# A change to a kernel

A Trainium2 kernel in Tile. Each change is traced through the code before it is run; then its result is given, and at the end why.

## The kernel

This version passes the check below. Parts that the changes do not touch are left out, as marked.

~~~python
import math
from contextlib import ExitStack
import concourse.bass as bass
import concourse.tile as tile
from concourse import mybir
from concourse._compat import with_exitstack
from concourse.masks import make_identity
F32 = mybir.dt.float32
BF16 = mybir.dt.bfloat16
AF = mybir.ActivationFunctionType
ALU = mybir.AluOpType
AX = mybir.AxisListType
P = 128
NB = 32
S = 64
D = 256
L = 1601
H = 16
NT = NB * S // P
E = 8
DI = 96
FF = 682
NF = 6
HID = 1024
# ... lines 25 to 28 left out
      "dw0", "dw1", "dw2", "dw3"]
BQ, BK, BV, BQ2, BK2, BV2, GC, GG, GF, DWB, DW = range(11)
R_XB, R_BO, R_BO2, R_PWB, R_EB, R_SL, R_END = 0, 256, 512, 768, 1024, 1032, 1048
@with_exitstack
def perceiver_kernel(ctx: ExitStack, tc: tile.TileContext, a: dict, out: bass.AP):
    nc = tc.nc
    PSUM = bass.MemoryType.PSUM
    const = ctx.enter_context(tc.tile_pool(name="const", bufs=1))
# ... lines 37 to 51 stand in the diff
        return x
    def load_ctx(b):
        t = big.tile([P, 2, L], F32, tag="ctxT", name=f"ctxT_{b}", bufs=2)
        nc.sync.dma_start(t, a["ctxT"][b].rearrange("(c p) l -> p c l", p=P))
        return t
    chv = const.tile([P, 2, len(CH)], F32, name="chv")
    nc.scalar.dma_start(chv, a["chv"])
    rows = const.tile([P, R_END], F32, name="rows")
# ... lines 60 to 76 left out
    nc.vector.tensor_scalar(mask2q, mask2, 0.25, None, ALU.mult)
    dist = const.tile([P, S], F32, name="dist")
    for hb in range(2):
        nc.gpsimd.iota(dist[hb * S:(hb + 1) * S, :], pattern=[[1, S]], base=0, channel_multiplier=-1,
                       allow_small_or_imprecise_dtypes=True)
    albi = const.tile([P, H, S], F32, name="albi")
    nc.vector.tensor_tensor(albi, rows[:, R_SL:R_SL + H].unsqueeze(2).to_broadcast([P, H, S]),
                            dist.unsqueeze(1).to_broadcast([P, H, S]), ALU.mult)
    gains = const.tile([P, 2, 3], F32, name="gains")
    nc.vector.tensor_scalar(gains, chv[:, :, GC:GC + 3], 1.0, 16.0, ALU.add, ALU.mult)
# ... lines 87 to 90 left out
    logits = const.tile([P, NT, E], F32, name="logits")
# ... lines 92 to 94 left out
    ypad = const.tile([P, 2, 2, S + 3], F32, name="ypad")
    nc.gpsimd.memset(ypad, 0.0)
    def layernorm(x, name):
        st = small.tile([P, 6], F32, tag="bnst", name=f"st_{name}")
        nc.vector.bn_stats(st, x)
        mv = small.tile([P, 2], F32, tag="bnmv", name=f"mv_{name}")
        nc.vector.bn_aggr(mv, st)
        ve = small.tile([P, 1], F32, tag="ve", name=f"ve_{name}")
# ... lines 103 to 109 stand in the diff
        sq = work.tile([P, D], F32, tag="sq", name=f"sq_{name}", bufs=1)
        ss = small.tile([P, 1], F32, tag="ss", name=f"ss_{name}")
        nc.scalar.activation(sq, x, AF.Square, accum_out=ss)
        sm = small.tile([P, 1], F32, tag="sm", name=f"sm_{name}")
# ... lines 114 to 138 stand in the diff
    def silu_mul(m, u, v, th):
        nc.scalar.activation(th, u, AF.Tanh, scale=0.5)
        nc.vector.scalar_tensor_tensor(th, th, 1.0, u, ALU.add, ALU.mult)
        nc.vector.scalar_tensor_tensor(m, th, 0.5, v, ALU.mult, ALU.mult)
    def layer0(ti, x, ctxs):
        csum = small.tile([P, 2, 2], F32, tag="csum", name=f"csum_{ti}")
        for b in range(2):
# ... lines 146 to 157 stand in the diff
        for c in range(2):
            nc.tensor.matmul(o, lhsT=mT[:, c].rearrange("p b s -> p (b s)"), rhs=w_xat[:, 2 + c, :],
# ... lines 160 to 167 stand in the diff
            for oc in range(2):
                mm2(o[:, oc, :], lambda c: w[:, c, oc * P:(oc + 1) * P], lambda c: xT[:, c, :])
# ... lines 170 to 184 stand in the diff
                for c in range(2):
                    nc.tensor.matmul(v_ps[h * S:(h + 1) * S, b, :], lhsT=xT[:, c, b * S:(b + 1) * S],
                                     rhs=w_v[:, c, :].rearrange("p (a h d) -> p h a d", h=2, d=16)[:, h],
                                     start=(c == 0), stop=(c == 1))
# ... lines 189 to 213 stand in the diff
                for i in range(4):
                    hp = 4 * oc + i
# ... lines 216 to 231 stand in the diff
        u_ps = mm_tile([P, 2, P], f"su_{ti}")
        v_ps = mm_tile([P, 2, P], f"sv_{ti}")
        for o, w in ((u_ps, w_s1), (v_ps, w_s3)):
# ... lines 235 to 246 stand in the diff
        used = [0]
        def tile_(shape, name):
            if math.prod(shape[1:]) <= 64:
                return small.tile(shape, F32, tag=f"r_{name}", name=f"r_{name}", bufs=1)
            n = math.prod(shape[1:])
            t = arena[:, used[0]:used[0] + n]
            used[0] += n
            dims = dict(zip("abc", shape[1:]))
            return t.rearrange(f"p ({' '.join(dims)}) -> p {' '.join(dims)}", **dims)
        mx = tile_([P, NT], "rmx")
        nc.vector.tensor_reduce(mx, logits, AX.X, ALU.max)
        sc = tile_([P, NT, E], "rsc")
        nc.vector.tensor_tensor(sc, logits, mx.unsqueeze(2).to_broadcast([P, NT, E]), ALU.subtract)
        nc.scalar.activation(sc, sc, AF.Exp)
        sm = tile_([P, NT], "rsm")
        nc.vector.tensor_reduce(sm, sc, AX.X, ALU.add)
        nc.vector.reciprocal(sm, sm)
        nc.vector.tensor_tensor(sc, sc, sm.unsqueeze(2).to_broadcast([P, NT, E]), ALU.mult)
        sb = tile_([P, NT, E], "rsb")
        nc.vector.tensor_tensor(sb, sc, rows[:, R_EB:R_EB + E].unsqueeze(1).to_broadcast([P, NT, E]), ALU.add)
        def ranks(v, n, name, kept=None):
            vi = v.unsqueeze(3).to_broadcast([P, NT, n, n])
            vj = v.unsqueeze(2).to_broadcast([P, NT, n, n])
            gt = work.tile([P, NT, n, n], F32, tag="w4k", name=f"gt_{name}", bufs=3)
            nc.vector.tensor_tensor(gt, vj, vi, ALU.is_gt)
            ge = work.tile([P, NT, n, n], F32, tag="w4k", name=f"ge_{name}", bufs=3)
            nc.vector.tensor_tensor(ge, vj, vi, ALU.is_ge)
            nc.vector.tensor_tensor(ge, ge, gt, ALU.subtract)
            low = lower[:, 0:n, 0:n].unsqueeze(1).to_broadcast([P, NT, n, n])
            nc.vector.tensor_tensor(ge, ge, low, ALU.mult)
            nc.vector.tensor_tensor(gt, gt, ge, ALU.add)
            if kept is not None:
                nc.vector.tensor_tensor(gt, gt, kept.unsqueeze(2).to_broadcast([P, NT, n, n]), ALU.mult)
            rk = tile_([P, NT, n], f"rk{n}")
# ... lines 281 to 286 left out
        gs = tile_([P, NT, 4], "rgs")
        nc.vector.tensor_reduce(gs, sb.rearrange("p t (g j) -> p t g j", j=2), AX.X, ALU.add)
        rk = ranks(gs, 4, "g")
        keep = tile_([P, NT, 4, 2], "keep")
        nc.vector.tensor_scalar(keep, rk.unsqueeze(3).to_broadcast([P, NT, 4, 2]), 2.0, None, ALU.is_lt)
        keep = keep.rearrange("p t g j -> p t (g j)")
        rk = ranks(sb, E, "e", keep)
        sel = tile_([P, 2, NT, E], "sel")
        for j in range(2):
            nc.vector.scalar_tensor_tensor(sel[:, j], rk, float(j), keep, ALU.is_equal, ALU.mult)
        wt = tile_([P, 2, NT], "wt")
        wse = tile_([P, 2, NT, E], "wse")
# ... lines 299 to 304 stand in the diff
        nc.tensor.matmul(c_ps, lhsT=ones, rhs=cnt, start=True, stop=True)
        call = tile_([P, E], "call")
        nc.vector.tensor_copy(call, c_ps)
        ends = tile_([P, E], "ends")
        nc.vector.tensor_tensor_scan(ends, ones[:, 0:E], call, 0.0, ALU.mult, ALU.add)
        begs = tile_([P, E], "begs")
        nc.vector.tensor_tensor(begs, ends, call, ALU.subtract)
        ridx = tile_([P, 2, NT], "ridx")
        nc.gpsimd.iota(ridx, pattern=[[1, 2], [2 * P, NT]], base=0, channel_multiplier=2,
                       allow_small_or_imprecise_dtypes=True)
        rb = ridx.rearrange("p j t -> p (j t)").unsqueeze(2).to_broadcast([P, 2 * NT, E])
        own = tile_([P, 2 * NT, E], "own")
        past = tile_([P, 2 * NT, E], "past")
# ... lines 318 to 363 stand in the diff
        nc.tensor.transpose(t[:, 0, :E * E], hsb, ident[:E * E, :E * E])
        hT = work.tile([P, E * E], F32, tag="rsb1", name="r_hT", bufs=1)
# ... lines 366 to 378 stand in the diff
        qbd = work.tile([P, 2, 2, 2, S], F32, tag="qbd", name=f"qbd_{ti}", bufs=1)
        for oc in range(2):
            for b in range(2):
# ... lines 382 to 388 stand in the diff
            for kc in range(4):
# ... lines 390 to 439 stand in the diff
                        for g in range(4):
                            t = tp_tile(f"tps_{ti}_{b}_{oc}_{i}_{g}")
                            if g < 3:
                                for j in range(4):
                                    k0 = (4 * g + j) * P
                                    nc.tensor.transpose(t[:, j, :], ss[i][:, k0:k0 + P], ident)
                                if g == 0:
                                    nc.vector.tensor_copy(pt[:, 4 * g:4 * g + 4, :], t)
                                else:
                                    nc.scalar.copy(pt[:, 4 * g:4 * g + 4, :], t)
# ... lines 450 to 455 stand in the diff
                        for i in pair:
# ... lines 457 to 462 stand in the diff
                nc.vector.tensor_copy(rsb, rs.unsqueeze(2).to_broadcast([P, 4, 32]))
                t = tp_tile(f"tpr_{ti}_{b}_{oc}")
                nc.tensor.transpose(t[:, 0, :], rsb.rearrange("p i r -> p (i r)"), ident)
                rm = work.tile([P, 2, S], F32, tag="rm", name=f"rm_{ti}_{b}_{oc}", bufs=1)
                nc.vector.tensor_tensor(rm, t[:, 0, :].rearrange("p (h q) -> p h q", h=2),
                                        mask2.unsqueeze(2).to_broadcast([P, 2, S]), ALU.mult)
# ... lines 469 to 514 stand in the diff
        nc.vector.memset(cc.rearrange("p a c (b s) -> p (a c b) s", b=2)[:, :, 0:1], 0.0)
# ... lines 516 to 539 stand in the diff
        x = new_x(f"x5_{ti}")
        nc.vector.tensor_tensor(x, o, xy, ALU.add)
        return x
    def quantised(v, n, tmp, sw, name):
        am = small.tile([P, 1], F32, tag="am", name=f"am_{name}")
        nc.vector.tensor_reduce(am, v, AX.X, ALU.max, apply_absolute_value=True)
        nc.vector.tensor_scalar(am, am, 1e-5, None, ALU.max)
        s = small.tile([P, 1], F32, tag="qs", name=f"qs_{name}")
        nc.vector.reciprocal(s, am)
        nc.vector.tensor_scalar(s, s, 127.0, None, ALU.mult)
        nc.vector.tensor_scalar(tmp, v, s, 127.0, ALU.mult, ALU.min)
        nc.vector.tensor_scalar(tmp, tmp, -128.0, MAGIC, ALU.max, ALU.add)
        tag, bufs = ("g2k", 5) if n == HID else ("qT", 2)
        q = work.tile([P, n], BF16, tag=tag, name=f"q_{name}", bufs=bufs)
# ... lines 554 to 560 stand in the diff
        nc.scalar.copy(qT, t[:, :n // P, :])
        return qT, d
# ... lines 563 to 584 stand in the diff
    w_xat = load_w("L0_xattn_WT", D, 4)
    w_q = load_w("L0_attn_WqT", D)
    w_k = load_w("L0_attn_WkT", D)
    w_v = load_w("L0_attn_WvT", D)
    w_o = load_w("L0_attn_WoT", D)
    w_gate = load_w("L0_ffn_w_gateT", E)
    w_s1 = load_w("L0_ffn_sw1T", D)
    w_s3 = load_w("L0_ffn_sw3T", D)
# ... lines 593 to 598 left out
    w_hg = const.tile([P, 2, 2 * DI], F32, name="w_hg")
    nc.gpsimd.dma_start(w_hg, a["L1_attn_w_hg"].rearrange("(c h) d e -> (h d) c e", c=2))
    w_go = const.tile([DI, 4, 64], F32, name="w_go")
    nc.gpsimd.dma_start(w_go, a["L1_attn_w_out"].rearrange("h e o -> e h o"))
    w_fg = const.tile([P, 2, NF * P], F32, name="w_fg")
    w_fv = const.tile([P, 2, NF * P], F32, name="w_fv")
    for w, name in ((w_fg, "L1_attn_w_gate"), (w_fv, "L1_attn_w_value")):
        nc.gpsimd.memset(w[:, :, FF:], 0.0)
        nc.gpsimd.dma_start(w[:, :, :FF], a[name].rearrange("(c p) f -> p c f", p=P))
    w_fo = const.tile([P, NF, D], F32, name="w_fo")
    nc.gpsimd.memset(w_fo[:, NF - 1, :], 0.0)
    nc.gpsimd.dma_start(w_fo[:, 0:NF - 1, :], a["L1_attn_w_ff_out"][0:(NF - 1) * P, :].rearrange("(f p) o -> p f o", p=P))
    nc.gpsimd.dma_start(w_fo[0:FF - (NF - 1) * P, NF - 1, :], a["L1_attn_w_ff_out"][(NF - 1) * P:FF, :])
    def ternary(name, chunks, cols):
        src = a[name].rearrange("(h c p) o -> h p c o", h=2, p=P)
        half = chunks // 2
        raw, part = [], small.tile([P, 2], F32, tag="csum", name=f"part_{name}")
        for h in range(2):
            t = work.tile([P, half * cols], F32, tag="w4k", name=f"raw_{name}_{h}", bufs=3)
            nc.gpsimd.dma_start(t.rearrange("p (c o) -> p c o", o=cols), src[h])
            nc.vector.tensor_reduce(part[:, h:h + 1], t, AX.X, ALU.add, apply_absolute_value=True)
            raw.append(t)
        t = mm_tile([P, 2], f"sum_{name}")
        nc.tensor.matmul(t, lhsT=ones, rhs=part, start=True, stop=True)
        s = small.tile([P, 1], F32, tag="qs", name=f"s_{name}")
        nc.vector.tensor_reduce(s, t, AX.X, ALU.add)
        nc.vector.tensor_scalar(s, s, 1.0 / (P * chunks * cols), 1e-5, ALU.mult, ALU.max)
        r = small.tile([P, 1], F32, tag="qd", name=f"r_{name}")
        nc.vector.reciprocal(r, s)
        q = const.tile([P, chunks, cols], BF16, name=f"wq_{name}")
        for h, t in enumerate(raw):
            nc.vector.tensor_scalar(t, t, r, 1.0, ALU.mult, ALU.min)
            nc.vector.tensor_scalar(t, t, -1.0, MAGIC, ALU.max, ALU.add)
            nc.vector.tensor_scalar(q[:, half * h:half * (h + 1), :].rearrange("p c o -> p (c o)"), t, -MAGIC, None,
                                    ALU.add)
        sw = const.tile([P, 1], F32, name=f"sw_{name}")
        nc.vector.tensor_scalar(sw, s, 1.0 / 127.0, None, ALU.mult)
# ... lines 636 to 652 stand in the diff
    def t(v):
        return np.ascontiguousarray(v.T)
    a = {
        "x": np.ascontiguousarray(g["x"].reshape(NB * S, D)),
        "ctxT": np.ascontiguousarray(g["ctx_1024"].transpose(0, 2, 1)),
        "L0_xattn_WT": t(g["L0_xattn_W"]),
    }
# ... lines 660 to 665 left out
    for name in ("w1", "w2", "w3"):
# ... lines 667 to 673 left out
def kernel(**inputs):
    import concourse.bacc as bacc
    from concourse.bass_utils import run_bass_kernel_spmd
    nc = bacc.Bacc("TRN2", target_bir_lowering=False, num_devices=1)
    arrays = _layout(inputs)
    aps = {k: nc.dram_tensor(k, v.shape, mybir.dt.from_np(v.dtype), kind="ExternalInput").ap()
           for k, v in arrays.items()}
    out = nc.dram_tensor("out", (NB * S, D), F32, kind="ExternalOutput").ap()
# ... lines 682 to 684 left out
    return r.results[0]["out"].reshape(NB, S, D)
~~~

## The check

Each version is built for the chip and then run in the instruction-level simulator with its race detector on. The run must end, and the outputs must be finite and agree with the reference within bounds. A version can fail by a data race, a semaphore race, a deadlock, NaN or inf, wrong values, a read of memory that it has not written, or a refusal by the build. The simulator fills memory that was never written with NaN and refuses most reads of bytes that still belong to an earlier tile. Tile gives a tile its slot at its first write; tiles of one tag take their slots in the order in which the code first writes them, while other ready work may be reordered; a deadlock over slots is found when the kernel is built.

## Change 1, to the kernel above

~~~diff
--- before.py
+++ after.py
@@ -37,15 +37,18 @@
     big = ctx.enter_context(tc.tile_pool(name="big", bufs=1))
     work = ctx.enter_context(tc.tile_pool(name="work", bufs=2))
     small = ctx.enter_context(tc.tile_pool(name="small", bufs=3))
-    ps_sc = ctx.enter_context(tc.tile_pool(name="ps_sc", bufs=2, space=PSUM))
+    ps_sc = ctx.enter_context(tc.tile_pool(name="ps_sc", bufs=3, space=PSUM))
     ps_tp = ctx.enter_context(tc.tile_pool(name="ps_tp", bufs=2, space=PSUM))
+    ps_o = ctx.enter_context(tc.tile_pool(name="ps_o", bufs=1, space=PSUM))
     ps_mm = ctx.enter_context(tc.tile_pool(name="ps_mm", bufs=2, space=PSUM))
-    def sc_tile(name):
-        return ps_sc.tile([P, 2, 512], F32, tag="sc", name=name)
+    def sc_tile(shape, name):
+        return ps_sc.tile(shape, F32, tag="sc", name=name)
     def tp_tile(name):
         return ps_tp.tile([P, 4, P], F32, tag="tp", name=name)
-    def mm_tile(shape, name):
-        return ps_mm.tile(shape, F32, tag="mm", name=name)
+    def o_tile(shape, name):
+        return ps_o.tile(shape, F32, tag="o", name=name)
+    def mm_tile(shape, name, dtype=F32):
+        return ps_mm.tile(shape, dtype, tag="mm", name=name)
     def load_x(ti):
         x = work.tile([P, D], F32, tag="x", name=f"x_{ti}")
         nc.sync.dma_start(x, a["x"][ti * P:(ti + 1) * P, :])
@@ -103,7 +106,7 @@
         nc.vector.tensor_scalar(ve, mv[:, 1:2], 1e-5, None, ALU.add)
         rstd = small.tile([P, 1], F32, tag="rstd", name=f"rstd_{name}")
         nc.gpsimd.tensor_tensor(rstd, ve, mhalf, ALU.pow)
-        xn = work.tile([P, D], F32, tag="xn", name=f"xn_{name}", bufs=3)
+        xn = work.tile([P, D], F32, tag="xn", name=f"xn_{name}")
         nc.vector.tensor_scalar(xn, x, mv[:, 0:1], rstd, ALU.subtract, ALU.mult)
         return xn
     def rms_scaled(x, name):
@@ -114,25 +117,25 @@
         nc.vector.tensor_scalar(sm, ss, 1e-24, None, ALU.max)
         rn = small.tile([P, 1], F32, tag="rn", name=f"rn_{name}")
         nc.gpsimd.tensor_tensor(rn, sm, mhalf, ALU.pow)
-        xs = work.tile([P, D], F32, tag="xn", name=f"xs_{name}", bufs=3)
+        xs = work.tile([P, D], F32, tag="xn", name=f"xs_{name}")
         nc.vector.tensor_scalar(xs, x, rn, None, ALU.mult)
         return xs
     def transposed_ps(x, name):
-        t = tp_tile(f"tp_{name}")
+        t = mm_tile([P, 2, P], f"tp_{name}")
         for c in range(2):
             nc.tensor.transpose(t[:, c, :], x[:, c * P:(c + 1) * P], ident)
         return t
     def transposed(x, name):
         t = transposed_ps(x, name)
         xT = work.tile([P, 2, P], F32, tag="xT", name=f"xT_{name}", bufs=2)
-        nc.scalar.copy(xT, t[:, 0:2, :])
+        nc.scalar.copy(xT, t)
         return xT
-    def plus_row(x, r, name):
-        t = work.tile([P, D], F32, tag="xb", name=f"xb_{name}", bufs=2)
+    def plus_row(x, r, name, tag="xb"):
+        t = work.tile([P, D], F32, tag=tag, name=f"xb_{name}", bufs=1)
         nc.gpsimd.tensor_tensor(t, x, rows[:, r:r + D], ALU.add)
         return t
     def new_x(name):
-        return work.tile([P, D], F32, tag="xnew", name=name, bufs=4)
+        return work.tile([P, D], F32, tag="xnew", name=name, bufs=3)
     def mm2(o, lhsT, rhs):
         for c in range(2):
             nc.tensor.matmul(o, lhsT=lhsT(c), rhs=rhs(c), start=(c == 0), stop=(c == 1))
@@ -146,12 +149,16 @@
             for c in range(2):
                 junk = big.tile([P, L], F32, tag="S", name=f"junk_{ti}_{b}_{c}", bufs=NS)
                 nc.scalar.activation(junk, ctxs[b][:, c, :], AF.Copy, accum_out=csum[:, c, b:b + 1])
+                yield
         mT = work.tile([P, 2, 2, S], F32, tag="qT", name=f"mT_{ti}")
         nc.vector.tensor_scalar(mT.rearrange("p c b s -> p (c b) s"),
                                 csum.rearrange("p c b -> p (c b)").unsqueeze(2).to_broadcast([P, 4, S]),
                                 1.0 / L, None, ALU.mult)
-        xT = transposed(layernorm(x, f"a{ti}"), f"a{ti}")
+        xn = layernorm(x, f"a{ti}")
         xb = plus_row(x, R_XB, f"a{ti}")
+        yield
+        xT = transposed(xn, f"a{ti}")
+        yield
         o = mm_tile([P, D], f"xat_{ti}")
         for c in range(2):
             nc.tensor.matmul(o, lhsT=xT[:, c, :], rhs=w_xat[:, c, :], start=(c == 0), stop=False)
@@ -160,8 +167,11 @@
                              start=False, stop=(c == 1))
         x = new_x(f"x1_{ti}")
         nc.vector.tensor_tensor(x, o, xb, ALU.add)
-        xT = transposed(layernorm(x, f"b{ti}"), f"b{ti}")
+        xn = layernorm(x, f"b{ti}")
         xb = plus_row(x, R_BO, f"b{ti}")
+        yield
+        xT = transposed(xn, f"b{ti}")
+        yield
         q_ps = mm_tile([P, 2, P], f"q0_{ti}")
         k_ps = mm_tile([P, 2, P], f"k0_{ti}")
         for o, w in ((q_ps, w_q), (k_ps, w_k)):
@@ -170,15 +180,25 @@
         qT = work.tile([P, 2, P], F32, tag="qT", name=f"qT_{ti}")
         for oc in range(2):
             nc.vector.tensor_scalar(qT[:, oc, :], q_ps[:, oc, :], chv[:, oc, BQ:BQ + 1], 0.25, ALU.add, ALU.mult)
-        s_ps = sc_tile(f"s0_{ti}")
+        kbds = {}
         for oc in range(2):
             for b in range(2):
                 kbd = work.tile([P, 8, S], F32, tag="g2k", name=f"kbd_{ti}_{oc}_{b}", bufs=5)
                 nc.vector.scalar_tensor_tensor(
                     kbd, k_ps[:, oc, b * S:(b + 1) * S].unsqueeze(1).to_broadcast([P, 8, S]),
                     chv[:, oc, BK:BK + 1], mask8.unsqueeze(2).to_broadcast([P, 8, S]), ALU.add, ALU.mult)
-                nc.tensor.matmul(s_ps[b * S:(b + 1) * S, oc, :], lhsT=qT[:, oc, b * S:(b + 1) * S],
-                                 rhs=kbd.rearrange("p h k -> p (h k)"), start=True, stop=True)
+                kbds[oc, b] = kbd.rearrange("p h k -> p (h k)")
+        yield
+        s = work.tile([P, H, S], F32, tag="w4k", name=f"s_{ti}", bufs=3)
+        for oc in range(2):
+            s_ps = mm_tile([P, 512], f"s0_{ti}_{oc}")
+            for b in range(2):
+                nc.tensor.matmul(s_ps[b * S:(b + 1) * S, :], lhsT=qT[:, oc, b * S:(b + 1) * S],
+                                 rhs=kbds[oc, b], start=True, stop=True)
+            r = slice(8 * oc, 8 * oc + 8)
+            nc.vector.tensor_tensor(s[:, r, :].rearrange("p h k -> p (h k)"), s_ps,
+                                    albi[:, r, :].rearrange("p h k -> p (h k)"), ALU.add)
+            yield
         v_ps = mm_tile([P, 2, P], f"v0_{ti}")
         for b in range(2):
             for h in range(2):
@@ -189,25 +209,27 @@
         for h in range(2):
             nc.scalar.copy(vbd[h * S:(h + 1) * S, :, :, h, :],
                            v_ps[h * S:(h + 1) * S].rearrange("p b (a d) -> p b a d", d=16))
-        s = work.tile([P, H, S], F32, tag="w4k", name=f"s_{ti}", bufs=3)
-        nc.vector.tensor_tensor(s.rearrange("p h k -> p (h k)"), s_ps.rearrange("p a n -> p (a n)"),
-                                albi.rearrange("p h k -> p (h k)"), ALU.add)
+        yield
         mx = small.tile([P, H], F32, tag="mx0", name=f"mx0_{ti}")
         nc.vector.tensor_reduce(mx, s, AX.X, ALU.max)
-        nc.vector.tensor_tensor(s, s, mx.unsqueeze(2).to_broadcast([P, H, S]), ALU.subtract)
+        nc.gpsimd.tensor_tensor(s, s, mx.unsqueeze(2).to_broadcast([P, H, S]), ALU.subtract)
+        yield
         nc.scalar.activation(s, s, AF.Exp)
+        yield
         sm = small.tile([P, H], F32, tag="sm0", name=f"sm0_{ti}")
         nc.vector.tensor_reduce(sm, s, AX.X, ALU.add)
         rs = small.tile([P, H], F32, tag="rs0", name=f"rs0_{ti}")
         nc.vector.reciprocal(rs, sm)
         nc.gpsimd.tensor_tensor(s, s, rs.unsqueeze(2).to_broadcast([P, H, S]), ALU.mult)
+        yield
         pT = work.tile([P, 8, P], F32, tag="w4k", name=f"pT_{ti}", bufs=3)
         for g in range(2):
-            t = tp_tile(f"tpp_{ti}_{g}")
+            t = mm_tile([P, 4, P], f"tpp_{ti}_{g}")
             for j in range(4):
                 hp = 4 * g + j
                 nc.tensor.transpose(t[:, j, :], s[:, 2 * hp:2 * hp + 2, :].rearrange("p h k -> p (h k)"), ident)
             nc.scalar.copy(pT[:, 4 * g:4 * g + 4, :], t)
+            yield
         o_ps = mm_tile([P, 2, P], f"o0_{ti}")
         for oc in range(2):
             for b in range(2):
@@ -216,16 +238,20 @@
                     nc.tensor.matmul(o_ps[32 * i:32 * i + 32, oc, b * S:(b + 1) * S],
                                      lhsT=vbd[:, b, hp].rearrange("p h d -> p (h d)"),
                                      rhs=pT[:, hp, b * S:(b + 1) * S], start=True, stop=True)
-        oT = work.tile([P, 2, P], F32, tag="oT", name=f"oT_{ti}")
+        oT = work.tile([P, 2, P], F32, tag="oT", name=f"oT_{ti}", bufs=1)
         for oc in range(2):
             nc.scalar.activation(oT[:, oc, :], o_ps[:, oc, :], AF.Identity, bias=chv[:, oc, BV:BV + 1])
+        yield
         o = mm_tile([P, D], f"wo_{ti}")
         mm2(o, lambda c: oT[:, c, :], lambda c: w_o[:, c, :])
         x = new_x(f"x2_{ti}")
         nc.vector.tensor_tensor(x, o, xb, ALU.add)
-        xT = transposed(layernorm(x, f"c{ti}"), f"c{ti}")
+        xn = layernorm(x, f"c{ti}")
+        yield
+        xT = transposed(xn, f"c{ti}")
         if ti == 0:
             nc.vector.tensor_copy(xf8T, xT[:, :, 0:E])
+        yield
         g_ps = mm_tile([P, E], f"lg_{ti}")
         mm2(g_ps, lambda c: xT[:, c, :], lambda c: w_gate[:, c, :])
         nc.vector.tensor_copy(logits[:, ti, :], g_ps)
@@ -235,12 +261,14 @@
             for oc in range(2):
                 mm2(o[:, oc, :], lambda c: w[:, c, oc * P:(oc + 1) * P], lambda c: xT[:, c, :])
         th = work.tile([P, 2, P], F32, tag="qT", name=f"th_{ti}")
-        m = work.tile([P, 2, P], F32, tag="oT", name=f"m0_{ti}")
+        m = work.tile([P, 2, P], F32, tag="oT", name=f"m0_{ti}", bufs=1)
         silu_mul(m, u_ps, v_ps, th)
+        yield
         o = mm_tile([P, D], f"so_{ti}")
         mm2(o, lambda c: m[:, c, :], lambda c: w_s2[:, c, :])
-        x3 = work.tile([P, D], F32, tag="x3", name=f"x3_{ti}")
+        x3 = work.tile([P, D], F32, tag="x3", name=f"x3_{ti}", bufs=1)
         nc.vector.tensor_tensor(x3, o, x, ALU.add)
+        yield
         return x3
     def routed(x):
         arena = big.tile([P, L], F32, tag="S", name="arena", bufs=NS)
@@ -299,6 +327,7 @@
         nc.vector.tensor_tensor(wse.rearrange("p j t e -> p j (t e)"), sel.rearrange("p j t e -> p j (t e)"),
                                 sc.rearrange("p t e -> p (t e)").unsqueeze(1).to_broadcast([P, 2, NT * E]), ALU.mult)
         nc.vector.tensor_reduce(wt, wse, AX.X, ALU.add)
+        yield
         cnt = tile_([P, E], "cnt")
         nc.vector.tensor_reduce(cnt, sel.rearrange("p j t e -> p e (j t)"), AX.X, ALU.add)
         c_ps = mm_tile([P, E], "cnt_ps")
@@ -318,46 +347,49 @@
         nc.vector.tensor_tensor(own, rb, begs.unsqueeze(1).to_broadcast([P, 2 * NT, E]), ALU.is_ge)
         nc.vector.tensor_tensor(past, rb, ends.unsqueeze(1).to_broadcast([P, 2 * NT, E]), ALU.is_ge)
         nc.vector.tensor_tensor(own, own, past, ALU.subtract)
+        yield
         z = work.tile([P, 2, E, E, E], F32, tag="w4k", name="r_z", bufs=3)
         nc.vector.memset(z, 0.0)
         for e in range(E):
             nc.vector.tensor_copy(z[:, :, e, e, :], xf8T)
-        a_ps = mm_tile([E * E, D], "a_ps")
+        a_ps = o_tile([E * E, D], "a_ps")
         for e in range(E):
-            w13 = work.tile([P, 2, D], F32, tag="g2k", name=f"w13_{e}", bufs=5)
+            w13 = big.tile([P, 2, D], F32, tag="v", name=f"w13_{e}", bufs=3)
             for h, name in enumerate(("w1", "w3")):
                 nc.sync.dma_start(w13[:, :, h * P:(h + 1) * P], a[name][e].rearrange("(c p) f -> p c f", p=P))
             for c in range(2):
                 nc.tensor.matmul(a_ps, lhsT=z[:, c, e].rearrange("p f t -> p (f t)"), rhs=w13[:, c, :],
                                  start=(e == 0 and c == 0), stop=(e == E - 1 and c == 1))
-        asb = work.tile([E * E, D], F32, tag="xn", name="asb", bufs=3)
+        asb = big.tile([E * E, D], F32, tag="S", name="asb", bufs=NS)
         nc.scalar.copy(asb, a_ps)
-        h_ps = mm_tile([E * E, P], "h_ps")
+        h_ps = o_tile([E * E, P], "h_ps")
         selr = sel.rearrange("p j t e -> p (j t) e")
         wtr = wt.rearrange("p j t -> p (j t)")
         n4 = 2 * NT // 4
         for g in range(n4):
             r = slice(4 * g, 4 * g + 4)
-            oh = work.tile([P, 4, E, E], F32, tag="qT", name=f"oh_{g}")
+            four = big.tile([P, 4, D], F32, tag="kt512", name=f"four_{g}", bufs=3)
+            oh = four[:, 0].rearrange("p (r e t) -> p r e t", r=4, e=E)
+            ohw = four[:, 1].rearrange("p (r k) -> p r k", r=4)
             nc.vector.tensor_tensor(oh, own[:, r, :].unsqueeze(3).to_broadcast([P, 4, E, E]),
                                     selr[:, r, :].unsqueeze(2).to_broadcast([P, 4, E, E]), ALU.mult)
-            ohw = work.tile([P, 4, E * E], F32, tag="oT", name=f"ohw_{g}")
             nc.vector.tensor_tensor(ohw, oh.rearrange("p r e t -> p r (e t)"),
                                     wtr[:, r].unsqueeze(2).to_broadcast([P, 4, E * E]), ALU.mult)
             t = tp_tile(f"tpo_{g}")
             for k in range(4):
                 nc.tensor.transpose(t[:E * E, k, :], ohw[:, k, :], ident)
-            ohT = work.tile([E * E, 4, P], F32, tag="g2k", name=f"ohT_{g}", bufs=5)
+            ohT = big.tile([E * E, 4, P], F32, tag="pt", name=f"ohT_{g}", bufs=NPT)
             nc.scalar.copy(ohT, t[:E * E])
-            g_ps = sc_tile(f"gps_{g}").rearrange("p a (r n) -> p (a r) n", n=D)
-            for k in range(4):
-                nc.tensor.matmul(g_ps[:, k, :], lhsT=ohT[:, k, :], rhs=asb, start=True, stop=True)
-            th = work.tile([P, 4, P], F32, tag="g2k", name=f"rth_{g}", bufs=5)
-            hr = work.tile([P, 4, P], F32, tag="g2k", name=f"rhr_{g}", bufs=5)
-            silu_mul(hr, g_ps[:, :, 0:P], g_ps[:, :, P:D], th)
-            for k in range(4):
-                nc.tensor.matmul(h_ps, lhsT=oh[:, k].rearrange("p e t -> p (e t)"), rhs=hr[:, k, :],
-                                 start=(g == 0 and k == 0), stop=(g == n4 - 1 and k == 3))
+            for k2 in range(0, 4, 2):
+                g_ps = sc_tile([P, 2, D], f"gps_{g}_{k2}")
+                for k in range(2):
+                    nc.tensor.matmul(g_ps[:, k, :], lhsT=ohT[:, k2 + k, :], rhs=asb, start=True, stop=True)
+                th, hr = (four[:, j].rearrange("p (k f) -> p k f", k=2) for j in (2, 3))
+                silu_mul(hr, g_ps[:, :, 0:P], g_ps[:, :, P:D], th)
+                for k in range(2):
+                    nc.tensor.matmul(h_ps, lhsT=oh[:, k2 + k].rearrange("p e t -> p (e t)"), rhs=hr[:, k, :],
+                                     start=(g == 0 and k2 + k == 0), stop=(g == n4 - 1 and k2 + k == 3))
+            yield
         hsb = work.tile([E * E, P], F32, tag="rm", name="hsb", bufs=1)
         nc.scalar.copy(hsb, h_ps)
         t = tp_tile("tph")
@@ -366,13 +398,15 @@
         nc.scalar.copy(hT, t[:, 0, :E * E])
         o = mm_tile([E, D], "r_ps")
         for e in range(E):
-            w2 = work.tile([P, D], F32, tag="xn", name=f"w2_{e}", bufs=3)
+            w2 = big.tile([P, D], F32, tag="v", name=f"w2_{e}", bufs=3)
             nc.sync.dma_start(w2, a["w2"][e])
             nc.tensor.matmul(o, lhsT=hT[:, e * E:(e + 1) * E], rhs=w2, start=(e == 0), stop=(e == E - 1))
         nc.vector.tensor_tensor(x[0:E, :], x[0:E, :], o, ALU.add)
-    def cross_attention(ti, x, ctxs):
-        xT = transposed(layernorm(x, f"d{ti}"), f"d{ti}")
-        xb = plus_row(x, R_BO2, f"d{ti}")
+        yield
+    def cross_attention(ti, x, ctxs, freed):
+        xn = layernorm(x, f"d{ti}")
+        xb = plus_row(x, R_BO2, f"d{ti}", "xb1")
+        xT = transposed(xn, f"d{ti}")
         q_ps = mm_tile([P, 2, P], f"q1_{ti}")
         for oc in range(2):
             mm2(q_ps[:, oc, :], lambda c: w_q2[:, c, oc * P:(oc + 1) * P], lambda c: xT[:, c, :])
@@ -382,7 +416,7 @@
                 nc.vector.scalar_tensor_tensor(
                     qbd[:, oc, b], q_ps[:, oc, b * S:(b + 1) * S].unsqueeze(1).to_broadcast([P, 2, S]),
                     chv[:, oc, BQ2:BQ2 + 1], mask2q.unsqueeze(2).to_broadcast([P, 2, S]), ALU.add, ALU.mult)
-        oT = work.tile([P, 2, P], F32, tag="oT", name=f"oT1_{ti}")
+        oT = work.tile([P, 2, P], F32, tag="oT1", name=f"oT1_{ti}", bufs=1)
         for b in range(2):
             cT = ctxs[b]
             kts, vs = [], []
@@ -390,50 +424,52 @@
                 n = min(512, L - 512 * kc)
                 kt = big.tile([P, 2, n], F32, tag=f"kt{n}", name=f"kt_{ti}_{b}_{kc}", bufs=3 if n == 512 else 1)
                 for oc in range(2):
-                    o = mm_tile([P, 512], f"kps_{ti}_{b}_{kc}_{oc}")
+                    o = sc_tile([P, 512], f"kps_{ti}_{b}_{kc}_{oc}")
                     mm2(o[:, :n], lambda c: w_k2[:, c, oc * P:(oc + 1) * P],
                         lambda c: cT[:, c, 512 * kc:512 * kc + n])
                     nc.scalar.activation(kt[:, oc, :], o[:, :n], AF.Identity, bias=chv[:, oc, BK2:BK2 + 1])
+                    yield
                 kts.append(kt)
             for vg in range(3):
                 v = big.tile([P, 4, D], F32, tag="v", name=f"v_{ti}_{b}_{vg}", bufs=3)
                 for j in range(0, 4, 2):
-                    o = mm_tile([P, 2, D], f"vps_{ti}_{b}_{vg}_{j}")
+                    o = sc_tile([P, 2, D], f"vps_{ti}_{b}_{vg}_{j}")
                     for jj in range(2):
                         k0 = (4 * vg + j + jj) * P
                         mm2(o[:, jj, :], lambda c: cT[:, c, k0:k0 + P], lambda c: w_v2[:, c, :])
                     nc.vector.tensor_copy(v[:, j:j + 2, :], o)
+                    yield
                 vs.append(v)
             v = big.tile([TAIL, 1, D], F32, tag="vtail", name=f"v_{ti}_{b}_3")
-            o = mm_tile([TAIL, D], f"vps_{ti}_{b}_3")
+            o = sc_tile([TAIL, D], f"vps_{ti}_{b}_3")
             mm2(o, lambda c: cT[:, c, L - TAIL:L], lambda c: w_v2[:, c, :])
             nc.vector.tensor_copy(v[:, 0, :], o)
             vs.append(v)
+            freed(b)
+            yield
             for oc in range(2):
-                mx = small.tile([P, 4, 2], F32, tag="mx1", name=f"mx1_{ti}_{b}_{oc}")
+                mx = small.tile([P, 4, 4], F32, tag="mx1", name=f"mx1_{ti}_{b}_{oc}")
                 nmx = small.tile([P, 4], F32, tag="nmx", name=f"nmx_{ti}_{b}_{oc}")
                 sums = small.tile([P, 4], F32, tag="sums", name=f"sums_{ti}_{b}_{oc}")
-                o_ps = mm_tile([P, P], f"o1_{ti}_{b}_{oc}")
+                o_ps = o_tile([P, P], f"o1_{ti}_{b}_{oc}")
                 for ip in range(0, 4, 2):
                     pair = (ip, ip + 1)
                     ss = {i: big.tile([P, L], F32, tag="S", name=f"S_{ti}_{b}_{oc}_{i}", bufs=NS) for i in pair}
-                    for g in range(2):
-                        n = min(1024, L - 1024 * g)
-                        pss = {i: sc_tile(f"s1_{ti}_{b}_{oc}_{i}_{g}") for i in pair}
-                        for j in range(2):
-                            w = min(512, n - 512 * j)
-                            for i in pair:
-                                r = slice(32 * i, 32 * i + 32)
-                                nc.tensor.matmul(pss[i][:, j, :w], lhsT=qbd[r, oc, b].rearrange("p h q -> p (h q)"),
-                                                 rhs=kts[2 * g + j][r, oc, :w], start=True, stop=True)
+                    for kc in range(4):
+                        n = min(512, L - 512 * kc)
                         for i in pair:
-                            nc.vector.tensor_scalar(ss[i][:, 1024 * g:1024 * g + n],
-                                                    pss[i].rearrange("p a n -> p (a n)")[:, :n], 1.0, None,
-                                                    ALU.mult, ALU.max, accum_out=mx[:, i, g:g + 1])
+                            r = slice(32 * i, 32 * i + 32)
+                            s_ps = sc_tile([P, 512], f"s1_{ti}_{b}_{oc}_{i}_{kc}")
+                            nc.tensor.matmul(s_ps[:, :n], lhsT=qbd[r, oc, b].rearrange("p h q -> p (h q)"),
+                                             rhs=kts[kc][r, oc, :], start=True, stop=True)
+                            nc.vector.tensor_scalar(ss[i][:, 512 * kc:512 * kc + n], s_ps[:, :n], 1.0, None,
+                                                    ALU.mult, ALU.max, accum_out=mx[:, i, kc:kc + 1])
+                        yield
                     nc.vector.tensor_reduce(nmx[:, ip:ip + 2], mx[:, ip:ip + 2, :], AX.X, ALU.max, negate=True)
                     for i in pair:
                         nc.scalar.activation(ss[i], ss[i], AF.Exp, bias=nmx[:, i:i + 1],
                                              accum_out=sums[:, i:i + 1])
+                    yield
                     pts = {}
                     for i in pair:
                         pt = big.tile([P, NK, P], F32, tag="pt", name=f"pt_{ti}_{b}_{oc}_{i}", bufs=NPT)
@@ -450,6 +486,8 @@
                             else:
                                 nc.tensor.transpose(t[:TAIL, 0, :], ss[i][:, L - TAIL:L], ident)
                                 nc.vector.tensor_copy(pt[:TAIL, NK - 1, :], t[:TAIL, 0, :])
+                            if g % 2:
+                                yield
                         pts[i] = pt
                     for k in range(NK):
                         kr = P if k < NK - 1 else TAIL
@@ -457,6 +495,7 @@
                             c0 = oc * P + 32 * i
                             nc.tensor.matmul(o_ps[32 * i:32 * i + 32, :], lhsT=vs[k // 4][:kr, k % 4, c0:c0 + 32],
                                              rhs=pts[i][:kr, k, :], start=(k == 0), stop=(k == NK - 1))
+                    yield
                 rs = small.tile([P, 4], F32, tag="rs1", name=f"rs1_{ti}_{b}_{oc}")
                 nc.vector.reciprocal(rs, sums)
                 rsb = work.tile([P, 4, 32], F32, tag="rsb1", name=f"rsb_{ti}_{b}_{oc}", bufs=1)
@@ -469,46 +508,56 @@
                 nc.vector.tensor_tensor(rm, rm, o_ps.rearrange("p (h q) -> p h q", h=2), ALU.mult)
                 nc.vector.scalar_tensor_tensor(oT[:, oc, b * S:(b + 1) * S], rm[:, 0, :], chv[:, oc, BV2:BV2 + 1],
                                                rm[:, 1, :], ALU.add, ALU.add)
+                yield
         o = mm_tile([P, D], f"wo1_{ti}")
         mm2(o, lambda c: oT[:, c, :], lambda c: w_o2[:, c, :])
-        x = new_x(f"x4_{ti}")
+        x = work.tile([P, D], F32, tag="x4", name=f"x4_{ti}", bufs=1)
         nc.vector.tensor_tensor(x, o, xb, ALU.add)
         return x
     def recurrent(ti, x):
         y = layernorm(x, f"e{ti}")
-        t = transposed_ps(rms_scaled(y, f"e{ti}"), f"e{ti}")
+        yb = plus_row(y, R_PWB, f"e{ti}")
+        xs = rms_scaled(y, f"e{ti}")
+        yield
+        t = transposed_ps(xs, f"e{ti}")
         cT = work.tile([P, 2, 2, S], F32, tag="sq", name=f"cT_{ti}", bufs=1)
         for c in range(2):
             nc.scalar.activation(ypad[:, c, :, 3:], t[:, c, :].rearrange("p (b s) -> p b s", b=2), AF.Copy,
                                  scale=gains[:, c, 0:1])
+        for c in range(2):
             nc.vector.tensor_scalar(cT[:, c], ypad[:, c, :, 3:], chv[:, c, DW + 3:DW + 4], chv[:, c, DWB:DWB + 1],
                                     ALU.mult, ALU.add)
             for k in range(3):
                 nc.vector.scalar_tensor_tensor(cT[:, c], ypad[:, c, :, k:k + S], chv[:, c, DW + k:DW + k + 1],
                                                cT[:, c], ALU.mult, ALU.add)
-        yb = plus_row(y, R_PWB, f"e{ti}")
+        yield
         o = mm_tile([P, D], f"pw_{ti}")
         mm2(o, lambda c: cT[:, c].rearrange("p b s -> p (b s)"), lambda c: w_pw[:, c, :])
         y = new_x(f"y1_{ti}")
         nc.vector.tensor_tensor(y, o, yb, ALU.add)
-        t = transposed_ps(rms_scaled(y, f"f{ti}"), f"f{ti}")
+        xs = rms_scaled(y, f"f{ti}")
+        yield
+        t = transposed_ps(xs, f"f{ti}")
         nT = work.tile([P, 2, P], F32, tag="xT", name=f"nT_{ti}", bufs=2)
         for c in range(2):
             nc.scalar.activation(nT[:, c, :], t[:, c, :], AF.Copy, scale=gains[:, c, 1:2])
-        hg = sc_tile(f"hg_{ti}").rearrange("p a (r c t) -> p a r c t", r=2, c=2)
-        for part in range(2):
-            for h in range(4):
-                r = slice(64 * (h % 2), 64 * (h % 2) + 64)
-                nc.tensor.matmul(hg[:DI, h % 2, part, h // 2, :], lhsT=w_hg[r, h // 2, part * DI:(part + 1) * DI],
-                                 rhs=nT[r, h // 2, :], start=True, stop=True)
+        yield
         def gt(name):
             return work.tile([DI, 2, 2, P], F32, tag="g2k", name=f"{name}_{ti}", bufs=5)
         gg, cc, zz, rr = gt("gg"), gt("cc"), gt("zz"), gt("rr")
-        nc.scalar.activation(gg, hg[:DI, :, 0], AF.Tanh, scale=0.5)
-        nc.scalar.activation(cc, hg[:DI, :, 1], AF.Tanh, scale=0.5)
+        for h in range(2):
+            hg = mm_tile([DI, 2, 2, P], f"hg_{ti}_{h}")
+            r = slice(64 * h, 64 * h + 64)
+            for part in range(2):
+                for c in range(2):
+                    nc.tensor.matmul(hg[:, part, c, :], lhsT=w_hg[r, c, part * DI:(part + 1) * DI],
+                                     rhs=nT[r, c, :], start=True, stop=True)
+            nc.scalar.activation(gg[:, h], hg[:, 0], AF.Tanh, scale=0.5)
+            nc.scalar.activation(cc[:, h], hg[:, 1], AF.Tanh, scale=0.5)
+            nc.vector.tensor_scalar(rr[:, h], hg[:, 0], 0.0, 0.5, ALU.max, ALU.add)
+        yield
         nc.gpsimd.tensor_scalar(zz, cc, 0.5, 0.5, ALU.mult, ALU.add)
         nc.vector.tensor_scalar(gg, gg, 0.0, 0.5, ALU.min, ALU.mult)
-        nc.vector.tensor_scalar(rr, hg[:DI, :, 0], 0.0, 0.5, ALU.max, ALU.add)
         nc.vector.tensor_tensor(gg, gg, rr, ALU.add)
         nc.vector.tensor_tensor(gg, gg, zz, ALU.mult)
         nc.vector.tensor_scalar(cc, cc, -0.5, 0.5, ALU.mult, ALU.add)
@@ -516,24 +565,31 @@
         hT = gt("hT")
         nc.vector.tensor_tensor_scan(hT.rearrange("p a c t -> p (a c t)"), cc.rearrange("p a c t -> p (a c t)"),
                                      gg.rearrange("p a c t -> p (a c t)"), 0.0, ALU.mult, ALU.add)
+        yield
         o = mm_tile([P, D], f"gru_{ti}")
         for h in range(4):
-            nc.tensor.matmul(o[:, 64 * h:64 * h + 64], lhsT=hT[:, h % 2, h // 2, :], rhs=w_go[:, h, :], start=True, stop=True)
+            nc.tensor.matmul(o[:, 64 * h:64 * h + 64], lhsT=hT[:, h % 2, h // 2, :], rhs=w_go[:, h, :],
+                             start=True, stop=True)
         y2 = new_x(f"y2_{ti}")
         nc.vector.tensor_tensor(y2, o, y, ALU.add)
-        xy = work.tile([P, D], F32, tag="xb", name=f"xy_{ti}", bufs=2)
+        xy = work.tile([P, D], F32, tag="xb", name=f"xy_{ti}", bufs=1)
         nc.gpsimd.tensor_tensor(xy, x, y2, ALU.add)
-        t = transposed_ps(rms_scaled(y2, f"g{ti}"), f"g{ti}")
+        xs = rms_scaled(y2, f"g{ti}")
+        yield
+        t = transposed_ps(xs, f"g{ti}")
         nT = work.tile([P, 2, P], F32, tag="xT", name=f"nT2_{ti}", bufs=2)
         for c in range(2):
             nc.scalar.activation(nT[:, c, :], t[:, c, :], AF.Copy, scale=gains[:, c, 2:3])
-        uv = [sc_tile(f"ff_{ti}_{k}").rearrange("p a (f t) -> p (a f) t", t=P) for k in range(2)]
-        for o, w in zip(uv, (w_fg, w_fv)):
-            for f in range(NF):
-                mm2(o[:, f, :], lambda c: w[:, c, f * P:(f + 1) * P], lambda c: nT[:, c, :])
+        yield
         th = work.tile([P, NF, P], F32, tag="w4k", name=f"fth_{ti}", bufs=3)
         m = work.tile([P, NF, P], F32, tag="w4k", name=f"fm_{ti}", bufs=3)
-        silu_mul(m, uv[0][:, :NF, :], uv[1][:, :NF, :], th)
+        for f0 in range(0, NF, 3):
+            uv = [mm_tile([P, 3, P], f"ff_{ti}_{f0}_{k}") for k in range(2)]
+            for o, w in zip(uv, (w_fg, w_fv)):
+                for f in range(3):
+                    mm2(o[:, f, :], lambda c: w[:, c, (f0 + f) * P:(f0 + f + 1) * P], lambda c: nT[:, c, :])
+            silu_mul(m[:, f0:f0 + 3, :], uv[0], uv[1], th[:, f0:f0 + 3, :])
+            yield
         o = mm_tile([P, D], f"ffo_{ti}")
         for f in range(NF):
             nc.tensor.matmul(o, lhsT=m[:, f, :], rhs=w_fo[:, f, :], start=(f == 0), stop=(f == NF - 1))
@@ -554,7 +610,8 @@
         nc.gpsimd.tensor_scalar(q, tmp, -MAGIC, 1.0, ALU.add, ALU.mult)
         d = small.tile([P, 1], F32, tag="qd", name=f"qd_{name}")
         nc.vector.tensor_tensor(d, am, sw, ALU.mult)
-        t = ps_tp.tile([P, 8, P], BF16, tag="tp", name=f"tpq_{name}")
+        yield
+        t = mm_tile([P, 8, P], f"tpq_{name}", BF16)
         for c in range(n // P):
             nc.tensor.transpose(t[:, c, :], q[:, c * P:(c + 1) * P], identb)
         qT = work.tile([P, n // P, P], BF16, tag=tag, name=f"qT_{name}", bufs=bufs)
@@ -563,22 +620,29 @@
     def bit_ffn(ti, x):
         n = layernorm(x, f"h{ti}")
         tmp = work.tile([P, D], F32, tag="sq", name=f"qt_{ti}", bufs=1)
-        qT, d = quantised(n, D, tmp, sw1, f"h{ti}")
-        h_ps = sc_tile(f"h1_{ti}")
+        qT, d = yield from quantised(n, D, tmp, sw1, f"h{ti}")
+        yield
+        h = work.tile([P, HID], F32, tag="w4k", name=f"h_{ti}", bufs=3)
         for k in range(2):
-            mm2(h_ps[:, k, :], lambda c: qT[:, c, :], lambda c: w_b1[:, c, 512 * k:512 * k + 512])
-        h = work.tile([P, HID], F32, tag="w4k", name=f"h_{ti}", bufs=3)
-        nc.scalar.activation(h, h_ps.rearrange("p a n -> p (a n)"), AF.Gelu, scale=d)
+            h_ps = mm_tile([P, 512], f"h1_{ti}_{k}")
+            mm2(h_ps, lambda c: qT[:, c, :], lambda c: w_b1[:, c, 512 * k:512 * k + 512])
+            nc.scalar.activation(h[:, 512 * k:512 * k + 512], h_ps, AF.Gelu, scale=d)
+        yield
         tmp = work.tile([P, HID], F32, tag="w4k", name=f"ht_{ti}", bufs=3)
-        qT, d = quantised(h, HID, tmp, sw2, f"i{ti}")
+        qT, d = yield from quantised(h, HID, tmp, sw2, f"i{ti}")
+        yield
         o = mm_tile([P, D], f"h2_{ti}")
         for c in range(8):
             nc.tensor.matmul(o, lhsT=qT[:, c, :], rhs=w_b2[:, c, :], start=(c == 0), stop=(c == 7))
         x6 = new_x(f"x6_{ti}")
         nc.vector.scalar_tensor_tensor(x6, o, d, x, ALU.mult, ALU.add)
         nc.sync.dma_start(out[ti * P:(ti + 1) * P, :], x6)
+    def tail(ti, x):
+        x = yield from recurrent(ti, x)
+        yield
+        yield from bit_ffn(ti, x)
     TAIL = L - (NK - 1) * P
-    NS, NPT = 3, 3
+    NS, NPT, PACE = 3, 3, 1
     order = list(range(1, NT)) + [0]
     x0 = load_x(order[0])
     ctx0 = [load_ctx(2 * order[0] + b) for b in range(2)]
@@ -636,17 +700,51 @@
         return q, sw
     w_b1, sw1 = ternary("L1_ffn_w1T", 2, HID)
     w_b2, sw2 = ternary("L1_ffn_w2T", 8, D)
-    x, ctxs = layer0(order[0], x0, ctx0), ctx0
+    class Steps:
+        def __init__(self, gen):
+            self.gen, self.done, self.value = gen, gen is None, None
+        def step(self):
+            if not self.done:
+                try:
+                    next(self.gen)
+                except StopIteration as e:
+                    self.done, self.value = True, e.value
+        def all(self):
+            while not self.done:
+                self.step()
+            return self.value
+    x, ctxs = Steps(layer0(order[0], x0, ctx0)).all(), ctx0
+    behind = Steps(None)
     for n, ti in enumerate(order):
-        x = cross_attention(ti, x, ctxs)
-        if n + 1 < NT:
-            nxt = order[n + 1]
-            x0, ctxs = load_x(nxt), [load_ctx(2 * nxt + b) for b in range(2)]
-            x_next = layer0(nxt, x0, ctxs)
-            if nxt == 0:
-                routed(x_next)
-        bit_ffn(ti, recurrent(ti, x))
-        x = x_next
+        nxt = order[n + 1] if n + 1 < NT else None
+        nctx = []
+        def freed(b):
+            if nxt is not None:
+                nctx.append(load_ctx(2 * nxt + b))
+        main, ahead = Steps(cross_attention(ti, x, ctxs, freed)), Steps(None)
+        count = 0
+        while not main.done:
+            main.step()
+            count += 1
+            if not behind.done:
+                if count % PACE == 0:
+                    behind.step()
+            elif len(nctx) == 2:
+                if ahead.gen is None:
+                    ahead = Steps(layer0(nxt, load_x(nxt), nctx))
+                if count % PACE == 0:
+                    ahead.step()
+        behind.all()
+        behind = Steps(tail(ti, main.value))
+        if nxt is None:
+            break
+        x, ctxs = ahead.all(), nctx
+        if nxt == 0:
+            last = Steps(routed(x))
+            while not (last.done and behind.done):
+                last.step()
+                behind.step()
+    behind.all()
 def _layout(inputs):
     import numpy as np
     g = {k: np.asarray(v) for k, v in inputs.items()}
~~~

### Trace

1. Hunks in order.
- Pools: `sc` becomes 3 one-bank slots, new `ps_o` has 1, `tp` 2, `mm` 2; `mm_tile` takes a dtype.
- `xn` 3 to 2, `xb` 2 to 1 with new tag `xb1`, `xnew` 4 to 3; `transposed_ps` moves to `mm`.
- `layer0` becomes a generator; scores split per `oc` through `mm`; the max subtract moves to GpSimd; `oT` and `x3` go to 1 buffer.
- `routed` becomes a generator; `w13`, `w2` on `v`; `asb` on `S`; `four` on `kt512`; `ohT` on `pt`; `a_ps`, `h_ps` on `o`.
- `cross_attention` yields, takes `freed`, projects through `sc`, scores in 512-column pieces, `mx` is [P,4,4], `x4` has its own tag.
- `recurrent`, `quantised`, `bit_ffn`, `tail` become generators; `hg` and `ff` are split.
- The driver uses `Steps`, `behind`, `ahead`, `last`.

2. Do the PSUM banks fit? Slots total 3+2+1+2 = 8. Largest shapes: [P,512] F32 is 2048 bytes, [P,8,P] BF16 is 2048, [DI,2,2,P] F32 is 2048, [P,2,D] is 2048, [P,3,P] is 1536. Every tile is one bank, and the PSUM page gives eight. SBUF: xn -1 KiB, xb -1+1, xnew -1 with x4 +1, oT -1 with oT1 +1, x3 -1, so about -2 KiB net; `mx1` grows by at most some hundreds of bytes. `four` is 4096 bytes, as is `kt512` [P,2,512]; `ohT`, `w13`, `asb` are smaller than their hosts. Space shrinks.

3. Which generators overlap? `main` runs with `behind` until that is done, then with `ahead`, which starts only at `len(nctx) == 2`. Steps of main per b: 8+6+1 = 15, then per `oc` two pairs of 4+1+2+1 = 8, plus 1, so 17; 34 for both; 49 per b, 98 in all. The tail yields about 10 in `recurrent`, 1 between, 5 in `bit_ffn`: 16. It ends near main's step 17. `freed(1)` falls at step 64, leaving 34 steps for a `layer0` of about 23. So tail and layer0 never interleave, and `ahead.gen` cannot still be None at `ahead.all()` for a non-final trip.

4. Can a single-buffer tile be rewritten in program order before its last reader? `x4`: written at main's end, read last by `xy` in the tail, around the tail's seventh step; the next write is about 90 steps later. `x3`: read by main's `layernorm` and `plus_row` in main's first step, rewritten by `ahead` after step 64. `xb1`: read at main's end, rewritten at the next main's start. `xb`: R_XB row read by x1, then R_BO row read by x2, then `yb` read by y1, then `xy` read by x5, all sequential since step 3. `oT`: read by the `wo` matmuls before `m`. None is held over a competitor.

5. Multi-buffer tags crossing yields. `xn` (2): main uses its one before its first yield; tail holds y and xs, two. `xnew` (3): y1 and y2 live, then x5, x6; enough. `g2k` (5): four `kbd` in layer0; gg, cc, rr, zz, hT in the tail, first written in that order, five exactly; q and qT of `bit_ffn` follow after their last reads. `w4k` (3): s and pT; fth and fm; h and ht. `S` (3): a main pair plus one junk at a time. `qT` (2): mT, qT, th successive. Program order always finds a free slot, so no slot cycle arises from these.

6. Is an `mm` tile (2 slots) held over a yield while main needs one? q_ps and k_ps are both consumed by `qT` and the `kbds` before `yield`. g_ps is read by the logits copy before v_ps needs a slot; u_ps and v_ps end at `silu_mul` before the yield. `uv` is a pair per f0, consumed in that step. `tpq` is written and copied after the yield. Main takes `mm` only in its first and last steps. Closed.

7. `routed` with `tail`. First routed step uses `gt`, `ge` from `w4k`, dead before its yield. Third step writes `z`, whose last read is in the a_ps matmuls of the same step. By then the tail is at hg or earlier, with no `w4k` tile. `arena` and `asb` take two of three `S`; tail takes none. `a_ps` is read into `asb` before `h_ps` is first written in the single `o` slot. `h_ps` keeps accumulating over yields; its bank belongs to no other tile, and the only `start=True` is g=0, k2+k=0; stop at g=n4-1, k2=2, k=1. The zero region therefore is cleared once.

8. Indices of `four`: [:,0] is 256 = 4*8*8 for oh, [:,1] 4*64 for ohw, [:,2] and [:,3] 2*128 for th and hr. Second k2 rewrites th and hr after the first h_ps matmuls read them, a WAR that Tile tracks. `silu_mul` has one PSUM input per vector instruction.

9. Main's score loop: kc=0..2 gives n=512, kc=3 gives 1601-1536 = 65, and `kts[3]` is [P,2,65]. `mx[:, i, kc:kc+1]` fills all four columns before the reduce over them. Row tiles i and i+1 write different `s_ps` tiles; the PSUM page warns of two row tiles in one bank. Reuse of a slot waits for the vector read of the former tile. For `hg`, h=0 uses rows 0-63 and h=1 rows 64-127, again in separate tiles. `o_ps` quadrants 32*i accumulate separately, per-quadrant bits as the same page states.

10. Values: s columns 8*oc..8*oc+8 match the former (a n) order and `albi`. `hg[:, part, c]` with h replaces h%2 and c replaces h//2; gg[:, h] keeps the layout that w_go reads as `hT[:, h % 2, h // 2, :]`. `rr` is read from hg within the same loop trip. The GpSimd subtract has SBUF operands only. The conv split writes each ypad half before its readers.

11. Context slots: `freed(b)` loads into `ctxT` (2) after every k and v matmul on `ctxs[b]`; the old layer0 junk reads came earlier. `nctx` is a fresh list per trip and main ends within it. `qT, d = yield from quantised(...)` delivers the return value, and `Steps` keeps `e.value`. At the last trip nxt is None, `break`, then `behind.all()` finishes tile 0's store.

12. The lines for `vbd`, `xf8T` and `NK` are left out; the printed uses keep their order. No fault was found. The riskiest new access is `x4` with one buffer across main and tail, closed by the step count (`behind.step()` drains 16 steps within 98). Forecast: the version is expected to pass.

Verdict before the run: it passes the check (chance of passing: 86 in 100).

### Result

The version passed the check.

## Why change 1 passed

A near version was refused by the build:

~~~text
ValueError: Not enough space for pool "small" with 3.3125 kb per partition, max_allocated=0 in MemoryType.SB. There was 0.78125 kb per partition left
  Pool allocated at kernel.py:39
  line 781, in kernel: perceiver_kernel(tc, aps, out)
~~~

From that version to this one (the hunks that bear on the fault; 2 others are left out):

~~~diff
--- before.py
+++ after.py
@@ -107,5 +107,5 @@
         rstd = small.tile([P, 1], F32, tag="rstd", name=f"rstd_{name}")
         nc.gpsimd.tensor_tensor(rstd, ve, mhalf, ALU.pow)
-        xn = work.tile([P, D], F32, tag="xn", name=f"xn_{name}", bufs=3)
+        xn = work.tile([P, D], F32, tag="xn", name=f"xn_{name}")
         nc.vector.tensor_scalar(xn, x, mv[:, 0:1], rstd, ALU.subtract, ALU.mult)
         return xn
@@ -118,5 +118,5 @@
         rn = small.tile([P, 1], F32, tag="rn", name=f"rn_{name}")
         nc.gpsimd.tensor_tensor(rn, sm, mhalf, ALU.pow)
-        xs = work.tile([P, D], F32, tag="xn", name=f"xs_{name}", bufs=3)
+        xs = work.tile([P, D], F32, tag="xn", name=f"xs_{name}")
         nc.vector.tensor_scalar(xs, x, rn, None, ALU.mult)
         return xs
@@ -131,10 +131,10 @@
         nc.scalar.copy(xT, t)
         return xT
-    def plus_row(x, r, name):
-        t = work.tile([P, D], F32, tag="xb", name=f"xb_{name}", bufs=2)
+    def plus_row(x, r, name, tag="xb"):
+        t = work.tile([P, D], F32, tag=tag, name=f"xb_{name}", bufs=1)
         nc.gpsimd.tensor_tensor(t, x, rows[:, r:r + D], ALU.add)
         return t
     def new_x(name):
-        return work.tile([P, D], F32, tag="xnew", name=name, bufs=4)
+        return work.tile([P, D], F32, tag="xnew", name=name, bufs=3)
     def mm2(o, lhsT, rhs):
         for c in range(2):
@@ -262,10 +262,10 @@
                 mm2(o[:, oc, :], lambda c: w[:, c, oc * P:(oc + 1) * P], lambda c: xT[:, c, :])
         th = work.tile([P, 2, P], F32, tag="qT", name=f"th_{ti}")
-        m = work.tile([P, 2, P], F32, tag="m0", name=f"m0_{ti}", bufs=1)
+        m = work.tile([P, 2, P], F32, tag="oT", name=f"m0_{ti}", bufs=1)
         silu_mul(m, u_ps, v_ps, th)
         yield
         o = mm_tile([P, D], f"so_{ti}")
         mm2(o, lambda c: m[:, c, :], lambda c: w_s2[:, c, :])
-        x3 = work.tile([P, D], F32, tag="x3", name=f"x3_{ti}")
+        x3 = work.tile([P, D], F32, tag="x3", name=f"x3_{ti}", bufs=1)
         nc.vector.tensor_tensor(x3, o, x, ALU.add)
         yield
@@ -361,5 +361,5 @@
                 nc.tensor.matmul(a_ps, lhsT=z[:, c, e].rearrange("p f t -> p (f t)"), rhs=w13[:, c, :],
                                  start=(e == 0 and c == 0), stop=(e == E - 1 and c == 1))
-        asb = work.tile([E * E, D], F32, tag="xn", name="asb", bufs=3)
+        asb = big.tile([E * E, D], F32, tag="S", name="asb", bufs=NS)
         nc.scalar.copy(asb, a_ps)
         h_ps = o_tile([E * E, P], "h_ps")
@@ -369,8 +369,9 @@
         for g in range(n4):
             r = slice(4 * g, 4 * g + 4)
-            oh = work.tile([P, 4, E, E], F32, tag="qT", name=f"oh_{g}")
+            four = big.tile([P, 4, D], F32, tag="kt512", name=f"four_{g}", bufs=3)
+            oh = four[:, 0].rearrange("p (r e t) -> p r e t", r=4, e=E)
+            ohw = four[:, 1].rearrange("p (r k) -> p r k", r=4)
             nc.vector.tensor_tensor(oh, own[:, r, :].unsqueeze(3).to_broadcast([P, 4, E, E]),
                                     selr[:, r, :].unsqueeze(2).to_broadcast([P, 4, E, E]), ALU.mult)
-            ohw = work.tile([P, 4, E * E], F32, tag="ohw", name=f"ohw_{g}", bufs=1)
             nc.vector.tensor_tensor(ohw, oh.rearrange("p r e t -> p r (e t)"),
                                     wtr[:, r].unsqueeze(2).to_broadcast([P, 4, E * E]), ALU.mult)
@@ -384,6 +385,5 @@
                 for k in range(2):
                     nc.tensor.matmul(g_ps[:, k, :], lhsT=ohT[:, k2 + k, :], rhs=asb, start=True, stop=True)
-                th = work.tile([P, 2, P], F32, tag="xT", name=f"rth_{g}_{k2}")
-                hr = work.tile([P, 2, P], F32, tag="xb", name=f"rhr_{g}_{k2}")
+                th, hr = (four[:, j].rearrange("p (k f) -> p k f", k=2) for j in (2, 3))
                 silu_mul(hr, g_ps[:, :, 0:P], g_ps[:, :, P:D], th)
                 for k in range(2):
@@ -399,5 +399,5 @@
         o = mm_tile([E, D], "r_ps")
         for e in range(E):
-            w2 = work.tile([P, D], F32, tag="xn", name=f"w2_{e}", bufs=3)
+            w2 = big.tile([P, D], F32, tag="v", name=f"w2_{e}", bufs=3)
             nc.sync.dma_start(w2, a["w2"][e])
             nc.tensor.matmul(o, lhsT=hT[:, e * E:(e + 1) * E], rhs=w2, start=(e == 0), stop=(e == E - 1))
@@ -406,5 +406,5 @@
     def cross_attention(ti, x, ctxs, freed):
         xn = layernorm(x, f"d{ti}")
-        xb = plus_row(x, R_BO2, f"d{ti}")
+        xb = plus_row(x, R_BO2, f"d{ti}", "xb1")
         xT = transposed(xn, f"d{ti}")
         q_ps = mm_tile([P, 2, P], f"q1_{ti}")
@@ -573,5 +573,5 @@
         y2 = new_x(f"y2_{ti}")
         nc.vector.tensor_tensor(y2, o, y, ALU.add)
-        xy = work.tile([P, D], F32, tag="xb", name=f"xy_{ti}", bufs=2)
+        xy = work.tile([P, D], F32, tag="xb", name=f"xy_{ti}", bufs=1)
         nc.gpsimd.tensor_tensor(xy, x, y2, ALU.add)
         xs = rms_scaled(y2, f"g{ti}")
~~~

The place most likely to break was SBUF space, since software pipelining asks for extra slots. The rule comes from the message: pool "small" needs 3.3125 KiB per partition and 0.78125 was left, so the near version was 2.53125 KiB short.

The differing lines free 5 KiB of "work", each a [P, D]-sized F32 slot of 1 KiB:
- `xn` goes from 3 slots to 2, along with moving `asb` and `w2`, both at `bufs=3`, to the "big" tags `S` and `v`.
- `xnew` goes from 4 to 3.
- `x3` goes from 2 to 1.
- tag `m0` is gone, because `m` shares `oT`.
- tag `ohw` is gone, because it lives in `four[:, 1]`.

The borrowed "big" tags do not grow: `four` is 4 KiB, exactly a `kt512` slot. By this count about 2.47 KiB remain after "small".

`xb` saves nothing: two slots become one `xb` and one `xb1`. That split makes the single slot safe. Main holds its row until `x4`, while the tail writes `yb` and `xy`; `plus_row(x, R_BO2, f"d{ti}", "xb1")` keeps them apart. The scratch `hr`, formerly tag "xb", also moved, into `four`. One shared `xb` slot would likely have been a slot deadlock (not run).

On a chip. No chip run of this version is shown, and a pass in the simulator leaves that open.

The trace in hindsight. The forecast was right. Step 2 decided space: its net -2 KiB against the first kernel recounts correctly. Steps 4 to 7 closed slot lifetimes.

Step 3 is false in "two pairs of 4+1+2+1 = 8": the `if g % 2` yield runs twice for each of two `i`, so a pair is 4+1+4+1 = 10. An `oc` is then 21, not 17, and b is 57, not 49. "98 in all" is 114 yields, 115 steps, and "step 64" is step 72. "leaving 34 steps" is 43.

Step 4 repeats "after step 64", and its "about 90 steps later" is about 108. Step 12's "16 steps within 98" is 17 within 115. The conclusions survive, with more margin.

Step 8 has the `h_ps` matmuls read `th` as well; they read only `oh` and `hr`, and `silu_mul` reads `th`. The order it relies on still holds.

Step 12 notes `NK` and `vbd` unseen; the pass settles both for the simulator.

To carry over. When a kernel is rewritten to interleave generators, sum the per-partition bytes of every tag and slot count it adds or drops, and check that a tile held across yields does not share a single-slot tag with the other generator.
